# A change to a kernel

A Trainium2 kernel in Tile for eight cores. Each change is traced through the code before it is run; then its result is given, and at the end why.

## The inputs

From the reference program:

~~~python
kernel_name = 'mk_xattn_ffn_d1_seqx_r4_d0751e'
~~~

The reference program's inputs, by name, type and shape, before any split over the cores:

~~~text
x: bfloat16 [16, 256, 256]
ctx_1024: bfloat16 [16, 256, 256]
L0_ffn_gate_w: bfloat16 [8, 256]
L0_ffn_gate_b: bfloat16 [8]
L0_ffn_w1: bfloat16 [8, 1024, 256]
L0_ffn_b1: bfloat16 [8, 1024]
L0_ffn_w2: bfloat16 [8, 256, 1024]
L0_ffn_b2: bfloat16 [8, 256]
~~~

## The kernel

This version passes the check below.

~~~python
import math
import concourse.bass as bass
from concourse import mybir
from concourse.kernels.custom_comms.operand import get_peer_info
from concourse.libnrt import ArmIdentity, PhysicalAddress
bf = mybir.dt.bfloat16
f32 = mybir.dt.float32
f16 = mybir.dt.float16
i32 = mybir.dt.int32
u32 = mybir.dt.uint32
A = mybir.AluOpType
AF = mybir.ActivationFunctionType
AX = mybir.AxisListType
ET = mybir.EngineType
GROUPS = [list(range(8))]
MASK = -1.0e18
EPS = 1e-5
C = 32
ES = 128
XCENG = "VVVV"
RELU = "SSSSSSSS SSSSSSSS SSSSSSSS SSSSSSSS".split()
ORDER = """
PZ:0 PM: PZ:2 PZ:3 PZ:1 PMf: LNa:1 LNa:0 LNb:1 LNb:0 XC:1 XC:0 GCa: QK:0,3 QK:0,1 VT:3 GCb: QK:0,0 GCd: QKs:0,3 QK:0,2
LNs:0 QK:1,1 LNa:2 GCt: QKs:0,2 VT:2 QK:1,3 GCc: VT:1 QKs:0,1 QK:1,2 LNs:1 QKs:1,3 LNb:2 VT:0 MX:0 LNs:2 QK:1,0 EXp:0
XC:2 QKs:1,2 QK:2,3 EXs:0 QKs:1,1 AV:0,1 AV:0,0 WT1p:0 AV:0,2 WT2p:1 AV:0,3 WT1s:0 QK:2,1 DNa:0 AVs:0,3 QK:2,0 WT2s:1
MX:1 AVs:0,2 QK:2,2 AVs:0,0 DNp:0 LNa:3 AVs:0,1 DNb:0 WBp: EXp:1 X1a:0 WT2p:0 WBs: EXs:1 LNb:3 X1b:0 WT1p:1 AV:1,1 XC:3
BNa:0 R1t:0 QK:3,2 QKs:2,3 R1c:0 BNb:0 AV:1,3 QK:3,1 R1l:0 RS:0 AV:1,2 WT1s:1 AVs:1,3 R2a:0 Z:0 QK:3,0 AVs:1,2 AV:1,0
LNs:3 R2b:0 DNa:1 AVs:1,1 WT2s:0 R2c:0 AVs:1,0 DNp:1 R2d:0 QKs:2,2 DNb:1 R2e:0 X1a:1 RK:0 QKs:2,1 R2f:0 X1b:1 R2g:0 MX:2
R1t:1 R2h:0 R2i:0 R1c:1 QK:3,3 DP:0 PTm:0 R1l:1 DPc:0 BNa:1 EXp:2 QKs:3,3 BNb:1 NPC: EXs:2 DS:0 RS:1 QKs:3,2 AV:2,1
AV:2,2 PTs:0 QKs:3,1 R2a:1 AV:2,0 R2b:1 L1:0,0 R2c:1 MX:3 Z:1 L1:0,1 RL:0,0 R2d:1 AV:2,3 L1:0,2 RL:0,1 EXp:3 L1:0,3
RL:0,2 R2e:1 DNa:2 L1:0,4 PTc:0 EXs:3 RK:1 AVs:2,3 RL:0,4 R2f:1 R2g:1 L1:0,5 R2h:1 AV:3,1 AVs:2,2 AV:3,3 RL:0,5 DP:1
RL:0,3 AV:3,2 AVs:2,1 DPc:1 L1:0,6 DNa:3 DNp:2 AVs:2,0 RL:0,6 L1:0,7 DNb:2 R2i:1 DS:1 DNp:3 AVs:3,3 RL:0,7 DNb:3 X1a:2
PTm:1 AV:3,0 AVs:3,1 PTs:1 X1b:2 AVs:3,2 PTc:1 AVs:3,0 BNa:2 R1t:2 X1a:3 L1:1,0 R1c:2 L1:1,1 X1b:3 RL:1,0 R1l:2 BNb:2
BNa:3 RS:2 R1t:3 BNb:3 L1:1,2 RS:3 L2:0,0 R2a:2 Z:2 R2b:2 R1c:3 R2c:2 RL:1,2 R2d:2 R2e:2 RL:1,1 L1:1,3 Z:3 YC:0,0 RK:2
R1l:3 RL:1,3 R2f:2 R2g:2 L1:1,4 R2h:2 L1:1,5 R2a:3 RL:1,4 DP:2 R2b:3 RL:1,5 R2c:3 R2i:2 L1:1,6 R2d:3 R2e:3 L1:1,7 RL:1,6
RK:3 L2:0,1 DPc:2 R2f:3 FBa: R2g:3 RL:1,7 R2h:3 DS:2 R2i:3 PTm:2 DP:3 YC:0,1 PTs:2 FBb: L2:1,1 DPc:3 FBc: RT:0 PTc:2
L1:2,0 YC:1,1 PTm:3 L1:2,1 DS:3 PTs:3 FB: L1:2,2 PTc:3 RL:2,1 CB:0 RL:2,0 L1:2,3 CBv:0 RL:2,2 L1:2,4 GA:0 L2:1,0 RL:2,4
RL:2,3 L1:2,5 YC:1,0 L1:2,6 RL:2,5 L1:2,7 RT:1 RL:2,6 L1:3,0 RL:2,7 L1:3,1 RL:3,0 L1:3,2 RL:3,1 CB:1 RL:3,2 L1:3,3 CBv:1
L1:3,4 L1:3,5 GA:1 L2:2,0 RL:3,5 RL:3,4 RL:3,3 L1:3,6 YC:2,0 L1:3,7 RL:3,6 L2:2,1 RL:3,7 L2:3,1 YC:2,1 RT:2 L2:3,0
YC:3,1 YC:3,0 CB:2 RT:3 CBv:2 GA:2 CB:3 CBv:3 GA:3
"""
PHYS = {ArmIdentity(k, n=128).logical: k for k in range(128)}
def eight(mask, rank):
    bits = [b for b in range(16) if mask >> b & 1]
    bits = bits[-8:] if rank % 2 else bits[:8]
    return sum(1 << b for b in bits)
def input_shard_spec():
    s = ("core_a", "core_b", "hbm")
    return {"x": (None, s, None), "ctx_1024": (None, s, None)}
def kernel(tc, ins, outs):
    nc = tc.nc
    with (
        tc.sbuf_pool(name="cst", bufs=1) as cst,
        tc.sbuf_pool(name="wk", bufs=4) as wk,
        tc.psum_pool(name="pa", bufs=2) as pa,
        tc.psum_pool(name="pm", bufs=1) as pm,
        tc.psum_pool(name="pf", bufs=3) as pf,
        tc.psum_pool(name="py", bufs=2) as py,
    ):
        rcv = [cst.tile([128, 8, 2, C], bf, name=f"rcv{t}") for t in range(4)]
        yR = [cst.tile([128, 2, 256], bf, name=f"yR{t}") for t in range(4)]
        ev = [cst.tile([128, 8, 256], bf, name=f"ev{t}") for t in range(4)]
        shared = [t[:] for t in rcv + yR + ev]
        with (
            tc.collective(replica_groups=GROUPS, shared_outs=shared, sems=12) as cc,
            tc.manual_schedule(engines={ET.PE, ET.DVE, ET.Activation, ET.Pool, ET.SP}),
        ):
            body(tc, nc, ins, outs, cst, wk, pa, pm, pf, py, cc, rcv, yR, ev)
def body(tc, nc, ins, outs, cst, wk, pa, pm, pf, py, cc, rcv, yR, ev):
    V, G, S, T, Y = nc.vector, nc.gpsimd, nc.scalar, nc.tensor, nc.sync
    x_d = ins["x"].rearrange("b u d -> (b u) d").rearrange("(p j) d -> p j d", p=128)
    c_d = ins["ctx_1024"].rearrange("b u d -> (b u) d").rearrange("(p j) d -> p j d", p=128)
    x2_d = ins["x"].rearrange("b (u j) d -> u b j d", j=4)
    w1_d, w2_d, b1_d, b2_d = (ins["L0_ffn_" + n] for n in ("w1", "w2", "b1", "b2"))
    gw_d, gb_d = ins["L0_ffn_gate_w"], ins["L0_ffn_gate_b"]
    out_d = outs[0].rearrange("b (r u j) d -> j u b r d", r=8, j=4)
    nc.scalar.preload_act_table_set("natural_log_exp_and_others")
    xs = cst.tile([128, 4, 256], bf, name="xs")
    cs = cst.tile([128, 4, 256], bf, name="cs")
    gw_n = cst.tile([8, 256], bf, name="gw_n")
    gb_b = cst.tile([128, 8], bf, name="gb_b")
    Y.dma_start(out=xs[:, 0:2], in_=x_d[:, 0:2])
    S.dma_start(out=cs[:, 0:2], in_=c_d[:, 0:2])
    Y.dma_start(out=gw_n[:], in_=gw_d[:, :])
    Y.dma_start(out=xs[:, 2:4], in_=x_d[:, 2:4])
    S.dma_start(out=cs[:, 2:4], in_=c_d[:, 2:4])
    Y.dma_start(out=gb_b[:], in_=gb_d[:].unsqueeze(0).to_broadcast([128, 8]))
    W1n = cst.tile([128, 8, 256], bf, name="W1n")
    W2n = cst.tile([128, 2, 1024], bf, name="W2n")
    b1n = cst.tile([8, 128], bf, name="b1n")
    b2n = cst.tile([128, 256], bf, name="b2n")
    pid = nc.partition_id(engines=(ET.SP, ET.Activation))
    Y.dma_start(out=W1n[:], in_=w1_d[bass.ds(pid, 1), :, :].rearrange("a (c p) d -> p (a c) d", p=128))
    Y.dma_start(out=W2n[:], in_=w2_d[bass.ds(pid, 1), :, :].rearrange("a (c p) d -> p (a c) d", p=128))
    Y.dma_start(out=b1n[:], in_=b1_d[bass.ds(pid, 1), :].rearrange("a (c p) -> (a c) p", p=128))
    Y.dma_start(out=b2n[:], in_=b2_d[bass.ds(pid, 1), :].to_broadcast([128, 256]))
    xp = cst.tile([128, 4, 256], bf, name="xp2")
    for u in range(8):
        Y.dma_start(out=xp[16 * u:16 * u + 16], in_=x2_d[u])
    idb = cst.tile([128, 128], bf, name="idb")
    msk = cst.tile([128, 16, 16], bf, name="msk")
    ones_b = cst.tile([128, 128], bf, name="ones_b")
    tri = cst.tile([128, 128], bf, name="tri")
    idh = cst.tile([128, 128], f16, name="idh")
    idf = cst.tile([128, 128], f32, name="idf")
    io8 = cst.tile([128, 8], f32, name="io8")
    ioS = cst.tile([128, 8, C], f16, name="ioS")
    eC = cst.tile([1, 8], bf, name="eC")
    zb = cst.tile([128, 512], bf, name="zb")
    epsc = cst.tile([128, 2], f32, name="epsc")
    pi = cst.tile([128, 2], i32, name="pi")
    pf_ = cst.tile([128, 2], f32, name="pf_")
    npc = cst.tile([128, 1], f32, name="npc")
    thr = cst.tile([128, 8], f32, name="thr")
    jra = cst.tile([128, 4, 8], f32, name="jra")
    ovo = cst.tile([128, 4, 8], bf, name="ovo")
    fbi = cst.tile([1, 9], i32, name="fbi")
    gb = cst.tile([128, 8], f32, name="gb")
    V.memset(epsc[:, 0:1], EPS)
    V.memset(epsc[:, 1:2], math.log(0.25))
    V.memset(zb[:], 0.0)
    V.memset(ones_b[:], 1.0)
    V.memset(msk[:], 0.0)
    G.affine_select(out=idb[:], in_=ones_b[:], pattern=[[-1, 128]], compare_op=A.is_equal, fill=0.0,
                    base=0, channel_multiplier=1)
    G.affine_select(out=msk[:], in_=msk[:], pattern=[[1, 16], [-1, 16]], compare_op=A.is_ge, fill=MASK,
                    base=0, channel_multiplier=0)
    G.affine_select(out=tri[:], in_=ones_b[:], pattern=[[1, 128]], compare_op=A.is_ge, fill=0.0,
                    base=0, channel_multiplier=-1)
    G.iota(io8[:], [[1, 8]], base=0, channel_multiplier=0, allow_small_or_imprecise_dtypes=True)
    G.iota(eC[:], [[ES, 8]], base=0, channel_multiplier=0, allow_small_or_imprecise_dtypes=True)
    G.iota(thr[:], [[ES, 8]], base=C, channel_multiplier=0, allow_small_or_imprecise_dtypes=True)
    G.iota(pi[:, 0:1], [[1, 1]], base=0, channel_multiplier=1)
    G.iota(ioS[:], [[ES, 8], [1, C]], base=1, channel_multiplier=0, allow_small_or_imprecise_dtypes=True)
    V.tensor_copy(out=idf[:], in_=idb[:])
    V.tensor_copy(out=idh[:], in_=idb[:])
    prm = cst.tile([128, 128], bf, name="prm")
    prf = cst.tile([128, 128], f32, name="prf")
    def PM():
        S.copy(out=prm[:].rearrange("p (u b) -> p u b", u=8), in_=idb[:].rearrange("p (b u) -> p u b", u=8))
    def PMf():
        S.copy(out=prf[:], in_=prm[:])
    small = pm.tile([128, 512], f32, name="small")
    def warm(n):
        w = pf.tile([128, 512], f32, tag="f", name="warm")
        for _ in range(n):
            T.matmul(w[:], idb[:], zb[:], start=True, stop=True)
    gT = cst.tile([128, 2, 8], f32, name="gT")
    gwf = cst.tile([8, 256], f32, name="gwf")
    gsum = cst.tile([8, 2], f32, name="gsum")
    gwc = cst.tile([8, 256], f32, name="gwc")
    def GCa():
        S.activation(out=gwf[:], in_=gw_n[:], func=AF.Identity, accum_out=gsum[:, 0:1])
    def GCb():
        S.mul(gsum[:, 1:2], gsum[:, 0:1], -1.0 / 256)
    def GCd():
        S.activation(out=gwc[:], in_=gwf[:], func=AF.Identity, bias=gsum[:, 1:2])
    def GCt():
        for dc in range(2):
            T.transpose(small[:, 480 + dc * 8:488 + dc * 8], gwc[:, dc * 128:dc * 128 + 128], idf[0:8, 0:8])
    def GCc():
        S.copy(out=gT[:].rearrange("p a b -> p (a b)"), in_=small[:, 480:496])
    def NPC():
        V.tensor_scalar(out=pi[:, 1:2], in0=pi[:, 0:1], scalar1=4, scalar2=None, op0=A.arith_shift_right)
        V.tensor_copy(out=pf_[:], in_=pi[:])
        V.tensor_scalar(out=npc[:], in0=pf_[:, 1:2], scalar1=float(16 - ES), scalar2=pf_[:, 0:1], op0=A.mult, op1=A.subtract)
        V.tensor_scalar(out=npc[:], in0=npc[:], scalar1=-1.0, scalar2=None, op0=A.add)
    vt = cst.tile([128, 4, 16, 16], bf, name="vt")
    xc = cst.tile([128, 4, 256], bf, name="xc")
    QB = [(4 * b, 4 * b + 4, 4 * b + 4) for b in range(4)]
    XCE = [{"V": V, "G": G}[c] for c in XCENG]
    class H:
        pass
    st = [H() for _ in range(4)]
    def new(t, name, shape, dt):
        a = wk.tile(shape, dt, tag=name, name=name)
        setattr(st[t], name, a)
        return a
    def LNa(t):
        V.bn_stats(out=new(t, "bs", [128, 6], f32)[:], in_=xs[:, t, :])
    def LNb(t):
        V.bn_aggr(out=new(t, "mv", [128, 2], f32)[:], in_=st[t].bs[:])
    def XC(t):
        XCE[t].tensor_scalar(out=xc[:, t], in0=xs[:, t], scalar1=st[t].mv[:, 0:1], scalar2=None, op0=A.subtract)
    def LNs(t):
        lv = new(t, "lv", [128, 1], f32)
        rq = new(t, "rq", [128, 1], f32)
        S.activation(out=lv[:], in_=st[t].mv[:, 1:2], func=AF.Ln, bias=epsc[:, 0:1])
        S.activation(out=rq[:], in_=lv[:], func=AF.Exp, scale=-0.5, bias=epsc[:, 1:2])
    def VT(t):
        S.copy(out=vt[:, t].rearrange("p d k -> p k d"), in_=cs[:, t, :].rearrange("p (k d) -> p k d", d=16))
    pq01 = [cst.tile([128, 8, 8, 16], bf, name=f"pq01_{t}") for t in range(4)]
    def PZ(t):
        V.memset(pq01[t][:, 0:4, 4:8, :], 0.0)
    def QK(t, b):
        q0, q1, nk = QB[b]
        p = new(t, f"pq{b}", [128, 4, nk, 16], bf)[:] if b > 1 else pq01[t][:, q0:q1, 0:nk, :]
        qv = xc[:, t, :].rearrange("p (q d) -> p q d", d=16)
        kv = cs[:, t, :].rearrange("p (k d) -> p k d", d=16)
        (G if b == 1 else V).tensor_tensor(
            out=p, in0=qv[:, q0:q1, :].unsqueeze(2).to_broadcast([128, 4, nk, 16]),
            in1=kv[:, 0:nk, :].unsqueeze(1).to_broadcast([128, 4, nk, 16]), op=A.mult)
    def pqt(t, b):
        return pq01[t] if b == 1 else getattr(st[t], f"pq{b}")
    def PQ(t, b):
        n = {1: [128, 8, 8, 8], 2: [128, 4, 12, 8], 3: [128, 4, 16, 8]}[b]
        p = pqt(t, b)
        V.tensor_tensor(out=new(t, f"pr{b}", n, bf)[:], in0=p[:, :, :, 0:8], in1=p[:, :, :, 8:16], op=A.add)
    def QKs(t, b):
        q0, q1, nk = QB[b] if b > 1 else (0, 8, 8)
        if b == 3:
            st[t].sp = pa.tile([128, 512], f32, tag="a", name="sp")[:, 0:256]
            T.matmul(st[t].sp, idb[:], msk[:].rearrange("p q k -> p (q k)"), start=True, stop=True)
        sv = st[t].sp.rearrange("p (q k) -> p q k", k=16)
        half = hasattr(st[t], f"pr{b}")
        src, n = (getattr(st[t], f"pr{b}"), 8) if half else (pqt(t, b), 16)
        for d in range(n):
            T.matmul(sv[:, q0:q1, 0:nk], idb[:], src[:, :, :, d], start=False, stop=d == n - 1, skip_group_check=True)
    def MX(t):
        ngm = new(t, "ngm", [128, 16], bf)
        V.tensor_reduce(out=ngm[:], in_=st[t].sp.rearrange("p (q k) -> p q k", k=16), axis=AX.X, op=A.max, negate=True)
    def EXp(t):
        T.matmul(st[t].sp.rearrange("p (q k) -> p q k", k=16), idb[:], st[t].ngm[:].unsqueeze(2).to_broadcast([128, 16, 16]),
                 start=False, stop=True, skip_group_check=True)
    def EXs(t):
        E = new(t, "E", [128, 16, 16], bf)
        S.activation(out=E[:].rearrange("p q k -> p (q k)"), in_=st[t].sp, func=AF.Exp, scale=st[t].rq[:])
    def DNa(t):
        V.tensor_reduce(out=new(t, "dn", [128, 16], f32)[:], in_=st[t].E[:], axis=AX.X, op=A.add)
    def DNp(t):
        T.matmul(small[:, 160 + 16 * t:176 + 16 * t], prf[:], st[t].dn[:], start=True, stop=True)
    def DNb(t):
        V.reciprocal(out=new(t, "ri", [128, 16], f32)[:], in_=small[:, 160 + 16 * t:176 + 16 * t])
    def AV(t, b):
        q0, q1, nk = QB[b]
        p = new(t, f"pv{b}", [128, 4, 16, nk], bf)
        (G if b == 1 else V).tensor_tensor(
            out=p[:], in0=st[t].E[:, q0:q1, 0:nk].unsqueeze(2).to_broadcast([128, 4, 16, nk]),
            in1=vt[:, t, :, 0:nk].unsqueeze(1).to_broadcast([128, 4, 16, nk]), op=A.mult)
    def PV(t, b):
        q0, q1, nk = QB[b]
        p = getattr(st[t], f"pv{b}")
        V.tensor_tensor(out=new(t, f"ps{b}", [128, 4, 16, nk // 2], bf)[:], in0=p[:, :, :, 0:nk // 2], in1=p[:, :, :, nk // 2:nk], op=A.add)
    def AVs(t, b):
        q0, q1, nk = QB[b]
        half = hasattr(st[t], f"ps{b}")
        src, nk = (getattr(st[t], f"ps{b}"), nk // 2) if half else (getattr(st[t], f"pv{b}"), nk)
        if b == 3:
            st[t].op = pa.tile([128, 512], f32, tag="a", name="op")[:, 0:256]
        ov = st[t].op.rearrange("p (q d) -> p q d", d=16)
        for k in range(nk):
            T.matmul(ov[:, q0:q1, :], prm[:], src[:, :, :, k], start=b == 3 and k == 0, stop=k == nk - 1,
                     skip_group_check=True)
    x1 = [cst.tile([128, 256], f32, name=f"x1_{t}") for t in range(4)]
    def X1a(t):
        on = new(t, "on", [128, 256], f32)
        V.tensor_tensor(out=on[:].rearrange("p (q d) -> p q d", d=16), in0=st[t].op.rearrange("p (q d) -> p q d", d=16),
                        in1=st[t].ri[:].unsqueeze(2).to_broadcast([128, 16, 16]), op=A.mult)
    def X1b(t):
        V.tensor_tensor(out=x1[t][:], in0=st[t].on[:], in1=xp[:, t], op=A.add)
    def R1t(t):
        st[t].xt = pf.tile([128, 512], f32, tag="f", name="xt")
        for dc in range(2):
            T.transpose(st[t].xt[:, dc * 128:dc * 128 + 128], x1[t][:, dc * 128:dc * 128 + 128], idf[:])
    def R1c(t):
        x1T = new(t, "x1T", [128, 2, 128], f32)
        S.copy(out=x1T[:].rearrange("p a b -> p (a b)"), in_=st[t].xt[:, 0:256])
    def R1l(t):
        for dc in range(2):
            T.matmul(small[:, 64 + 8 * t:72 + 8 * t], st[t].x1T[:, dc, :], gT[:, dc, :], start=dc == 0, stop=dc == 1)
    def BNa(t):
        V.bn_stats(out=new(t, "bs2", [128, 6], f32)[:], in_=x1[t][:])
    def BNb(t):
        V.bn_aggr(out=new(t, "mv2", [128, 2], f32)[:], in_=st[t].bs2[:])
    def RS(t):
        lv = new(t, "lv2", [128, 1], f32)
        r = new(t, "r2", [128, 1], f32)
        S.activation(out=lv[:], in_=st[t].mv2[:, 1:2], func=AF.Ln, bias=epsc[:, 0:1])
        S.activation(out=r[:], in_=lv[:], func=AF.Exp, scale=-0.5)
    def R2a(t):
        V.scalar_tensor_tensor(out=new(t, "l1", [128, 8], f32)[:], in0=small[:, 64 + 8 * t:72 + 8 * t], scalar=st[t].r2[:], in1=gb[:],
                               op0=A.mult, op1=A.add)
    def R2b(t):
        V.max(out=new(t, "mx", [128, 8], f32)[:], in_=st[t].l1[:])
    def R2c(t):
        V.max_index(out=new(t, "ix", [128, 8], u32)[:], in_max=st[t].mx[:], in_values=st[t].l1[:])
    def R2d(t):
        V.tensor_copy(out=new(t, "ixf", [128, 1], f32)[:], in_=st[t].ix[:, 0:1])
    def R2e(t):
        V.tensor_scalar(out=new(t, "oh", [128, 8], bf)[:], in0=io8[:], scalar1=st[t].ixf[:], scalar2=None, op0=A.is_equal)
    def RK(t):
        rk = small[:, 96 + 8 * t:104 + 8 * t]
        T.matmul(rk, ones_b[0:1, :], eC[:], start=True, stop=True)
        T.matmul(rk, tri[:], st[t].oh[:], start=False, stop=True, skip_group_check=True)
    def R2f(t):
        V.tensor_tensor(out=jra[:, t, :], in0=small[:, 96 + 8 * t:104 + 8 * t], in1=st[t].oh[:], op=A.mult)
    def R2g(t):
        V.tensor_reduce(out=new(t, "sl", [128, 1], f32)[:], in_=jra[:, t, :], axis=AX.X, op=A.add)
    def R2h(t):
        V.tensor_scalar(out=new(t, "pmx", [128, 8 * C], bf)[:], in0=ioS[:].rearrange("p e c -> p (e c)"), scalar1=st[t].sl[:],
                        scalar2=None, op0=A.is_equal)
    def R2i(t):
        V.tensor_copy(out=new(t, "s16", [128, 1], f16)[:], in_=st[t].sl[:])
    def Z(t):
        z = new(t, "z", [128, 256], bf)
        G.tensor_scalar(out=z[:], in0=x1[t][:], scalar1=st[t].mv2[:, 0:1], scalar2=st[t].r2[:], op0=A.subtract, op1=A.mult)
    def DP(t):
        st[t].xp = pf.tile([128, 512], f32, tag="f", name="xp")
        for dc in range(2):
            T.matmul(st[t].xp[:, dc * 256:dc * 256 + 256], st[t].z[:, dc * 128:dc * 128 + 128], st[t].pmx[:], start=True, stop=True)
    def DPc(t):
        snd = new(t, "snd", [128, 8, 2, C], bf)
        S.copy(out=snd[:].rearrange("p e a c -> p a e c"), in_=st[t].xp[:].rearrange("p (a e c) -> p a e c", a=2, c=C))
    def DS(t):
        inc = cc.remote_dma_broadcast_einops(rcv[t][:].rearrange("p r a c -> p r (a c)"), st[t].snd[:].rearrange("p s a c -> p s (a c)"),
                                             remote_sem=cc.sems[t], rearrange="R p S f -> S p R f")
        cc.wait_inc(cc.sems[t], inc, acquire=[rcv[t][:]])
    PT = [cst.tile([128, 2, 128], bf, name=f"PT{t}") for t in range(4)]
    def PTm(t):
        st[t].sr = pf.tile([128, 512], f32, tag="f", name="sr")
        T.matmul(st[t].sr[:, 0:128], st[t].s16[:].to_broadcast([128, 128]), idh[:], start=True, stop=True)
    def PTs(t):
        S.activation(out=new(t, "srw", [128, 128], f16)[:], in_=st[t].sr[:, 0:128], func=AF.Identity, bias=npc[:, 0:1])
    def PTc(t):
        for b in range(2):
            G.tensor_scalar(out=PT[t][:, b, :], in0=st[t].srw[:], scalar1=16.0 * b, scalar2=None, op0=A.is_equal)
    def FBa():
        V.tensor_tensor(out=ovo[:], in0=jra[:], in1=thr[:].unsqueeze(1).to_broadcast([128, 4, 8]), op=A.is_gt)
    def FBb():
        T.matmul(small[0:1, 128:160], ones_b[:, 0:1], ovo[:].rearrange("p t e -> p (t e)"), start=True, stop=True)
    def FBc():
        with nc.allow_low_precision(reason="a count up to 512"):
            V.tensor_reduce(out=fbi[:, 0:8], in_=small[0:1, 128:160].rearrange("p (t e) -> p e t", e=8), axis=AX.X, op=A.add)
            V.tensor_reduce(out=fbi[:, 8:9], in_=small[0:1, 128:160], axis=AX.X, op=A.add)
    zT = cst.tile([128, 2, 512], bf, name="fzT")
    uT = cst.tile([128, 2, 1024], bf, name="fuT")
    vT = cst.tile([128, 8, 256], bf, name="fvT")
    fhT = cst.tile([128, 8, 512], bf, name="fhT")
    cT = cst.tile([128, 8], f32, name="fcT")
    b2e = cst.tile([128, 256], bf, name="fb2")
    fy = cst.tile([128, 256], f32, name="fy")
    fof = cst.tile([128, 4], f32, name="fof")
    fW1 = cst.tile([128, 8, 256], bf, name="fW1")
    fW2 = cst.tile([128, 2, 1024], bf, name="fW2")
    fb1 = cst.tile([8, 128], bf, name="fb1")
    def FB():
        eng = (ET.PE, ET.Activation, ET.DVE, ET.SP, ET.Pool)
        n = nc.values_load(fbi[0:1, 8:9], engines=eng, min_val=0, max_val=512)
        with tc.If(n > 0):
            p = small
            for dc in range(2):
                for t in range(4):
                    T.matmul(p[:, t * 128:t * 128 + 128], st[t].z[:, dc * 128:dc * 128 + 128], idb[:], start=True, stop=True)
                S.copy(out=zT[:, dc, :], in_=p[:])
            with tc.For_i(0, 8, 1) as e:
                ne = nc.values_load(fbi[0:1, bass.ds(e, 1)], engines=eng, min_val=0, max_val=512)
                with tc.If(ne > 0):
                    Y.dma_start(out=fW1[:], in_=w1_d[bass.ds(e, 1), :, :].rearrange("a (c p) d -> p (a c) d", p=128))
                    Y.dma_start(out=fW2[:], in_=w2_d[bass.ds(e, 1), :, :].rearrange("a (c p) d -> p (a c) d", p=128))
                    Y.dma_start(out=fb1[:], in_=b1_d[bass.ds(e, 1), :].rearrange("a (c p) -> (a c) p", p=128))
                    Y.dma_start(out=b2e[:], in_=b2_d[bass.ds(e, 1), :].to_broadcast([128, 256]))
                    T.matmul(p[:, 0:8], fb1[:], idb[0:8, 0:8], start=True, stop=True)
                    S.copy(out=cT[:], in_=p[:, 0:8])
                    for dc in range(2):
                        for g in range(2):
                            for hc in range(4):
                                T.matmul(p[:, hc * 128:hc * 128 + 128], fW1[:, 4 * g + hc, dc * 128:dc * 128 + 128], idb[:], start=True, stop=True)
                            S.copy(out=uT[:, dc, 512 * g:512 * g + 512], in_=p[:])
                    for g in range(4):
                        for hc in range(2):
                            for dc in range(2):
                                k = 2 * g + hc
                                T.matmul(p[:, (2 * hc + dc) * 128:(2 * hc + dc) * 128 + 128], fW2[:, dc, k * 128:k * 128 + 128], idb[:], start=True, stop=True)
                        S.copy(out=vT[:, 2 * g:2 * g + 2, :].rearrange("p a b -> p (a b)"), in_=p[:])
                    for hc in range(8):
                        for dc in range(2):
                            T.matmul(p[:], uT[:, dc, hc * 128:hc * 128 + 128], zT[:, dc, :], start=dc == 0, stop=dc == 1)
                        S.activation(out=fhT[:, hc, :], in_=p[:], func=AF.Relu, bias=cT[:, hc:hc + 1])
                    V.tensor_copy(out=fof[:].unsqueeze(2), in_=ovo[:, :, bass.ds(e, 1)])
                    for t in range(4):
                        for hc in range(8):
                            T.matmul(p[:, 0:256], fhT[:, hc, t * 128:t * 128 + 128], vT[:, hc, :], start=hc == 0, stop=hc == 7)
                        V.tensor_tensor(out=fy[:], in0=p[:, 0:256], in1=b2e[:], op=A.add)
                        V.scalar_tensor_tensor(out=x1[t][:], in0=fy[:], scalar=fof[:, t:t + 1], in1=x1[t][:], op0=A.mult, op1=A.add)
    w1T = cst.tile([128, 2, 1024], bf, name="w1T")
    w2T = cst.tile([128, 8, 256], bf, name="w2T")
    b1T = cst.tile([128, 8], f32, name="b1T")
    pws = {}
    def WT1p(dc):
        pw = pws["1", dc] = pf.tile([128, 8, 128], bf, tag="f", name="pw")
        for hc in range(8):
            T.transpose(pw[:, hc, :], W1n[:, hc, dc * 128:dc * 128 + 128], idb[:])
    def WT1s(dc):
        S.copy(out=w1T[:, dc, :], in_=pws["1", dc][:].rearrange("p a b -> p (a b)"))
    def WT2p(q):
        pw = pws["2", q] = pf.tile([128, 4, 2, 128], bf, tag="f", name="pw2")
        for hc in range(4):
            for dc in range(2):
                T.transpose(pw[:, hc, dc, :], W2n[:, dc, (4 * q + hc) * 128:(4 * q + hc) * 128 + 128], idb[:])
    def WT2s(q):
        S.copy(out=w2T[:, 4 * q:4 * q + 4, :].rearrange("p a b -> p (a b)"), in_=pws["2", q][:].rearrange("p a b c -> p (a b c)"))
    def WBp():
        pws["b"] = pf.tile([128, 1024], bf, tag="f", name="pb")
        T.transpose(pws["b"][:, 0:8], b1n[:], idb[0:8, 0:8])
    def WBs():
        S.copy(out=b1T[:], in_=pws["b"][:, 0:8])
    def L1(t, hc):
        hp = st[t].__dict__.setdefault("hp", {})
        hp[hc] = pf.tile([128, 512], f32, tag="f", name="hp")[:, 0:256]
        for dc in range(2):
            mv = rcv[t][:, :, dc, :].rearrange("p r (b c) -> p b r c", c=16)
            T.matmul(hp[hc], w1T[:, dc, hc * 128:hc * 128 + 128], mv, start=dc == 0, stop=dc == 1)
    def RL(t, hc):
        if not hasattr(st[t], "hT"):
            new(t, "hT", [128, 8, 256], bf)
        hT, hp = st[t].hT, st[t].hp[hc]
        if RELU[t][hc] == "S":
            S.activation(out=hT[:, hc, :], in_=hp, func=AF.Relu, bias=b1T[:, hc:hc + 1])
        else:
            V.tensor_scalar(out=hT[:, hc, :], in0=hp, scalar1=b1T[:, hc:hc + 1], scalar2=0.0, op0=A.add, op1=A.max)
    def L2(t, b):
        yp = st[t].__dict__.setdefault("yp", {})
        yp[b] = py.tile([128, 512], f32, tag="y", name="yp")[:, 0:256]
        for hc in range(8):
            T.matmul(yp[b], st[t].hT[:, hc, b * 128:b * 128 + 128], w2T[:, hc, :], start=hc == 0, stop=hc == 7)
    def YC(t, b):
        if not hasattr(st[t], "yS"):
            new(t, "yS", [128, 2, 256], bf)
        V.tensor_tensor(out=st[t].yS[:, b, :], in0=st[t].yp[b], in1=b2n[:], op=A.add)
    def RT(t):
        sem = cc.sems[4 + t]
        inc = cc.remote_dma_broadcast_einops(yR[t][:], st[t].yS[:], remote_sem=sem, rearrange="R (S c) b f -> S (R c) b f")
        cc.wait_inc(sem, inc, acquire=[yR[t][:]])
    def CB(t):
        fp = st[t].fp = py.tile([128, 512], f32, tag="y", name="fp")[:, 0:256]
        for b in range(2):
            T.matmul(fp, PT[t][:, b, :], yR[t][:, b, :], start=b == 0, stop=b == 1)
    def CBv(t):
        V.tensor_tensor(out=new(t, "mine", [128, 256], bf)[:], in0=st[t].fp, in1=x1[t][:], op=A.add)
    def GA(t):
        sem = cc.sems[8 + t]
        for arm in tc.SwitchCoreId([ET.Pool], n=128):
            rank = arm.logical % 8
            dst = PhysicalAddress.from_phys(PHYS[arm.logical - rank])
            info = get_peer_info(arm.pa, dst)
            cc.remote_dma(ev[t][:, rank, :], st[t].mine[:], remote_sem=sem, pid=info.peer_pid,
                          routing_id=info.peer_routing_id, dma_engine_mask=eight(info.peer_dma_mask, rank))
            if rank == 0:
                cc.wait_inc(sem, 64, acquire=[ev[t][:]])
    def OUT():
        with tc.If(pid == 0):
            for t in range(4):
                for u in range(8):
                    (S if t > 1 and u % 2 else Y).dma_start(out=out_d[t, u], in_=ev[t][16 * u:16 * u + 16])
    fns = dict(locals())
    warm(7)
    G.tensor_copy(out=gb[:], in_=gb_b[:])
    for name in ORDER.split():
        fn, args = name.split(":")
        fns[fn](*map(int, filter(None, args.split(","))))
    OUT()
~~~

## The check

Each version is built for the chip and then run in the instruction-level simulator with its race detector on. The run must end, and the outputs must be finite and agree with the reference within bounds. A version can fail by a data race, a semaphore race, a deadlock, NaN or inf, wrong values, a read of memory that it has not written, or a refusal by the build. The simulator fills memory that was never written with NaN and refuses most reads of bytes that still belong to an earlier tile. Tile gives a tile its slot at its first write; tiles of one tag take their slots in the order in which the code first writes them, while other ready work may be reordered; a deadlock over slots is found when the kernel is built.

## Change 1, to the kernel above

~~~diff
--- before.py
+++ after.py
@@ -450,8 +450,7 @@
     def OUT():
         with tc.If(pid == 0):
             for t in range(4):
-                for u in range(8):
-                    (S if t > 1 and u % 2 else Y).dma_start(out=out_d[t, u], in_=ev[t][16 * u:16 * u + 16])
+                Y.dma_start(out=out_d[t], in_=ev[t][:].rearrange("(u b) r d -> u b r d", u=8))
     fns = dict(locals())
     warm(7)
     G.tensor_copy(out=gb[:], in_=gb_b[:])
~~~

### Trace

1. The diff has one hunk, in `OUT`.
   - It removes 32 DMAs, `out_d[t, u]` from `ev[t][16 * u:16 * u + 16]`, of which 8 are on the Activation queue (t = 2, 3 with odd u).
   - It adds four DMAs on SP, `out_d[t]` from `ev[t][:].rearrange("(u b) r d -> u b r d", u=8)`.
   - No pool tag, PSUM bank or semaphore name changes. The buffers touched are `ev[0..3]` and the output.

2. Shapes on the DRAM side: `out_d` is `"b (r u j) d -> j u b r d"` with r=8, j=4.
   - From `x2_d` and the eight 16-partition loads of `xp`, a core holds u = 8 and b = 16, so the output has 256 positions for each of 16 b.
   - `out_d[t]` is [8, 16, 8, 256]. Its steps in elements are u: 4·256 = 1024, b: 256·256 = 65536, r: 32·256 = 8192, d: 1.
   - The source view is [8, 16, 8, 256] too, so counts match. First trip t=0, middle t=2, last t=3 all have this shape.

3. Does the row order agree with what the tile holds?
   - `prm` turns partition (b u) into (u b), and `xp` is loaded with partition 16u + b.
   - `ev[t]` partition 16u + b therefore belongs to (u, b), and slot r to the sending rank.
   - Old u=0 read partitions 0..15, u=3 read 48..63, u=7 read 112..127. The new logical index names the same elements. As index arithmetic the change is right.

4. Is the data there when SP reads it?
   - `GA` has `cc.wait_inc(sem, 64, acquire=[ev[t][:]])` for each t, and `OUT` follows every `GA` in the code.
   - The new read still goes through tile `ev[t]`, so its dependence on that acquire remains. The lines that turn it into an SP wait are generated, not printed.
   - The Activation queue loses its stores inside `tc.If(pid == 0)`. No printed wait names those stores, and SP already issued the others. Nothing here points to a hang.

5. Is the output written twice anywhere?
   - Within one DMA, u moves 1024 elements, r 8192 and b 65536, with d covering 256. The largest u offset is 7·1024 = 7168, below 8192; the largest r offset plus that is 64512, below 65536.
   - Different t are 256 elements apart, and 3·256 + 255 = 1023 is below 1024. All destination elements are distinct, so the four DMAs may overlap in time.

6. Is the source pattern legal for a DMA?
   - `ev[t]` is [128, 8, 256] bf16, a row of 2048 elements or 4096 bytes.
   - After the rearrange, dim 0 is u with a step of 16 rows and count 8. Dim 1 is b with a step of one whole row and count 16. Then r has step 256, count 8, and d has step 1, count 256.
   - Dim 1 is thus a later dim that steps whole partitions. The Trainium skill's DMA page lists exactly this form, an SBUF tensor with its partition dim split in two: it builds, but the partition is taken from dim 0 only and later steps are applied inside that partition's row.

7. Could the two source dims fold back into one partition dim of 128?
   - On the source alone, the steps would fit a fold: 16·row is 16 times b's step of one row. On the destination, u has step 1024 and b has step 65536, and 16·65536 is not 1024, so the destination cannot fold.
   - The pair cannot become two plain 128-row patterns with one common outer dim. The printed lines contain no split into eight transfers, which the removed loop over u supplied.
   - The exemption the skill gives is for a destination walked through a DGE shape register. Here SBUF is the source with a static pattern, so it does not apply.

8. Following the reading by hand for t=0:
   - u=0, b=0 reads partition 0, bytes 0..4095 of `ev[0]`, which is right.
   - u=0, b=1 reads partition 0 at byte 4096, past the row's end.
   - u=3, b=8 reads partition 48 at byte 32768.
   - u=7, b=15 reads partition 112 at bytes 61440..65535.
   - Only partitions 0, 16, …, 112 are read, each for 64 KiB where the tile owns 4 KiB.

9. What lies there? The tile addresses are not printed. The `cst` pool holds tiles such as `gw_n`, with only partitions 0..7 written, and `fW1` or `uT`, written only when `FB`'s branch is taken. Neighbouring `ev` tiles may also be read before their own acquire. Never-written bytes are therefore well within reach.

10. Weighing: synchronisation, index order and destination hold. The fault is the source's second dim, present at t=0 on every schedule. The expected first sign is an access outside the tile that meets unwritten memory. NaN or wrong outputs, or a refusal of the operand, are the alternatives. A simulator that reads the pattern flat would let it pass. The forecast is a failure by an out-of-bounds read.

Verdict before the run: it reads memory that it has not written, or goes out of bounds (chance of passing: 30 in 100).

### Result

The version read memory that it had not written, or went out of bounds.

~~~text
concourse.bass_interp.WorkerFailure: Worker process crashed during simulation: 1 (exit code 1)
Worker 1 raised ValueError: ev0_120: access pattern [[32768, 8], [256, 128], [1, 256]] at element offset 0, with 2-byte elements, spans bytes [0, 65536) of each partition, counted from the tensor's first byte there, but the tensor's bytes there are [0, 4096). On trn2 a run past the end does not wrap into the next partition: it lands on whatever is allocated after the tensor in the same one. Keep the access inside the tensor, or allocate one tensor that covers the whole range
~~~

## Why change 1 failed

Another version passed the same check. Against the failing version:

~~~diff
--- before.py
+++ after.py
@@ -450,7 +450,7 @@
     def OUT():
         with tc.If(pid == 0):
             for t in range(4):
-                Y.dma_start(out=out_d[t], in_=ev[t][:].rearrange("(u b) r d -> u b r d", u=8))
+                Y.dma_start(out=out_d[t].rearrange("u b r d -> u (b r) d"), in_=ev[t][:])
     fns = dict(locals())
     warm(7)
     G.tensor_copy(out=gb[:], in_=gb_b[:])
~~~

The cause is the new source `ev[t][:].rearrange("(u b) r d -> u b r d", u=8)`. `ev[t]` is [128, 8, 256] bf16, so a row is 2048 elements or 4096 bytes. Splitting the partition dim gives u a step of 16·2048 = 32768, count 8, and leaves b as a later dim stepping one row, 2048. As 8·256 = 2048, b and r merge to step 256, count 128, which is the `[[32768, 8], [256, 128], [1, 256]]` printed.

The deciding rule is on the DMA skill page and in the message: the partition comes from dim 0 only, and later steps run inside that partition's row. The run is (127·256 + 256)·2 = 65536 bytes against the 4096 the tensor has, so the check fails already at t=0, offset 0.

The repair keeps `in_=ev[t][:]`, whose dim 0 is 128 partitions, and reshapes the DRAM side to `"u b r d -> u (b r) d"`. This merges evenly there, because 8·8192 = 65536 is b's step, and the flat order (u, b, r, d) stays the same. That is a cure.

The original `ev[t][16 * u:16 * u + 16]` took its partitions from dim 0, which protected it. A run on the chip would go wrong too: by the page, measured on trn2, such a DMA runs but mis-addresses, so wrong bytes would be stored in the output.

The trace in hindsight. The forecast was right. Step 6 decided it by finding b as a later dim that steps whole partitions, and step 8's addresses (4096 for b=1, 61440..65535 for b=15) agree with the span printed. Step 9 rested on a guess about neighbouring tiles, whose addresses are not printed; the message needs none of it, since the span alone exceeds the tensor. Step 10's doubt that a flat reading might pass is settled: the simulator does not read it flat. Step 7's search for a fold on both sides was not needed: the passing version leaves the source at 128 partitions and merges only the DRAM side. The index order of step 3 and the destination offsets of step 5 are borne out by that version.

To carry over. When several SBUF-side DMAs are merged into one with a rearrange, check that only dim 0 of the SBUF pattern steps partitions and that the later dims stay within one row of the tile; do any split of the partition dim on the DRAM side.
